# A change to a kernel

A Trainium2 kernel in raw Bass. Each change is traced through the code before it is run; then its result is given, and at the end why.

## The inputs

From the reference program:

~~~python
kernel_name = 'mk_xattn_ffn_d2_seqx_r4_5df01b'
~~~

The reference program's inputs, by name, type and shape:

~~~text
x: float32 [2, 1024, 256]
ctx_1024: float32 [2, 154, 256]
mask_SxS2_fk1: float32 [1024, 154]
L0_xattn_Wq: float32 [256, 256]
L0_xattn_bq: float32 [256]
L0_xattn_Wk: float32 [256, 256]
L0_xattn_bk: float32 [256]
L0_xattn_Wv: float32 [256, 256]
L0_xattn_bv: float32 [256]
L0_ffn_w_router: float32 [16, 256]
L0_ffn_gate_up_proj: float32 [16, 256, 1024]
L0_ffn_down_proj: float32 [16, 512, 256]
L0_ffn_w_gate: float32 [512, 256]
L0_ffn_w_up: float32 [512, 256]
L0_ffn_w_down: float32 [256, 512]
L1_xattn_fm_w: float32 [16, 16]
L1_xattn_fm_b: float32 [16]
L1_xattn_fc_w: float32 [256, 512]
L1_xattn_fc_b: float32 [256]
L1_ffn_centroids: float32 [64, 256]
L1_ffn_expert_biases: float32 [64]
L1_ffn_Ws_up: float32 [256, 128]
L1_ffn_Ws_down: float32 [128, 256]
L1_ffn_W_up: float32 [64, 256, 128]
L1_ffn_W_down: float32 [64, 128, 256]
~~~

## The kernel

This version passes the check below. Parts that the changes do not touch are left out, as marked.

~~~python
import math
from contextlib import ExitStack
import concourse.bass as bass
from concourse import mybir
F32 = mybir.dt.float32
F16 = mybir.dt.float16
I32 = mybir.dt.int32
U32 = mybir.dt.uint32
ALU = mybir.AluOpType
ACT = mybir.ActivationFunctionType
X_AXIS = mybir.AxisListType.X
P = 128
# ... lines 13 to 15 left out
def build(nc, x, ctxT, mask, WqT, bq, Wk, bk, Wv, bv, w_routerT, gate_up, down, w_gateT, w_upT, w_downT,
# ... lines 17 to 19 left out
    NT = TOK // P
# ... lines 21 to 24 left out
    E0, _, F2 = gate_up.shape
# ... lines 26 to 30 left out
    NH = D // HD
    FD = 2 * HD
    HG = P // FD
    NG = NH // HG
    NX0 = 32
    NX1 = 192
    assert NX0 >= E0 - 1 + TOK // P and NX1 >= E1 - 1 + TOK * TOP1 // P
    RING = 8
    GROUPS0, GROUPS1 = NX0 // RING, NX1 // RING
    scaled0 = nc.dram_tensor("scaled0", [TOK, D], F32).ap()
    routed0 = nc.dram_tensor("routed0", [NX0 * P, D], F32).ap()
# ... lines 42 to 52 left out
    with ctx:
# ... lines 54 to 57 left out
        for shared, names in (
# ... lines 59 to 66 left out
            ("counts0_steps", ("rank0", "sel_sum0")),
# ... lines 68 to 87 left out
        for i in range(4):
            LATER[f"sums_in{i}"] = (f"w0_in{i}", 32 * NX0 // 4)
        for i, (name, loads) in enumerate((("ctx_in", NB + 6), ("mask_in", 1), ("ffn0_in", 4), ("small1_in", 6))):
            LATER[f"sums_in{4 + i}"] = (name, 16 * loads)
        for k in range(RING):
            LATER[f"placed{k}"] = (f"rows_in{k}", 16 * GROUPS0)
        for name, before in (("x1T_ps", "x0T_ps"), ("x1T", "x0T"), ("up1_ps", "eg0_ps"), ("w_now", "sg0x"), ("h1T", "e0T"),
                             ("dn1_ps", "dn0"), ("y1_1", "y0")):
            LATER[name] = (before, NX0)
        def S(name):
            name = STEPS[name][0] if name in STEPS else name
            name = LATER[name][0] if name in LATER else name
            if name not in sems:
                sems[name] = ctx.enter_context(nc.semaphore(name))
            return sems[name]
        def nth(name, n):
            if name in LATER:
                return n + LATER[name][1]
            if name not in STEPS:
                return n
            _, step, steps = STEPS[name]
            return n * steps + (step - steps)
        def some(n):
            return not (isinstance(n, int) and n <= 0)
# ... lines 112 to 116 left out
        ones_row = sb("ones_row", [1, P])
# ... lines 118 to 133 left out
        rank = sb("rank", [P, NT, E0])
# ... lines 135 to 140 left out
        base = sb("base", [P, E0])
# ... lines 142 to 146 left out
        token_of = sb("token_of", [P, NX0], I32)
# ... lines 148 to 203 left out
        wr = r(KC, E0)
# ... lines 205 to 218 left out
        key0 = r(NT, E0)
        head_at = r(HG, SL)
        one_lo0 = r(4 * P // 2).bitcast(F16).rearrange("p (k n) -> p k n", k=4)
        one_hi0 = r(4 * NX0 // 2).bitcast(F16).rearrange("p (k n) -> p k n", k=4)
# ... lines 223 to 229 left out
        ofT, oT, inv_wide = r(NG, P), r(NG, P), r(NH, FD)
        th1, hs1T = r(P), r(P)
        yg_even, xn3, xn3T, qf = r(D), r(D), r(KC, P), r(2, NG, P)
        q = carver(Q)
        kbd, vb, vl = q(NB, NH, S2), q(NB, NH, FD), q(NB, NH, FD)
        fcw, wsu, wsd, cen = q(NG, D), q(KC, F1), q(D), q(KC, E1)
        fcb, ebb = q(D), q(E1)
        fm2, fmr, fmc, fmk = q(2, P), q(P), q(1), q(1)
# ... lines 238 to 245 left out
        def bank(b):
            return PS[:, b, :]
        x_t = x.rearrange("(t p) d -> p t d", p=P)
        out_t = out.rearrange("(t p) d -> t p d", p=P)
        block = ctx.enter_context(nc.Block())
        def chunks(a):
            return a.rearrange("(c p) n -> p c n", p=P)
        def tile_loop(eng, body):
            body(0)
            with eng.Fori(1, NT - 1, 1) as t:
                body(t)
            body(NT - 1)
        def group_loop(eng, groups, body):
            body(0)
            with eng.Fori(1, groups - 1, 1) as n:
                body(n)
            body(groups - 1)
        def xn4(t):
            return pay[:, t % PAY, 0:D]
        def yg(u):
            return yg_odd[:, :] if u % 2 else yg_even
        def row(ap, t):
            return ap[:, bass.ts(t, 1), :].rearrange("p a d -> p (a d)")
        @block.sync
        def _(sp):
            for b in range(NB):
                sp.dma_start(cT[:, b], chunks(ctxT[b])).then_inc(S("ctx_in"), 16)
            for dst, src in ((wk, Wk), (wq, WqT), (wv, Wv)):
                sp.dma_start(dst, chunks(src)).then_inc(S("ctx_in"), 16)
            sp.dma_start(bkc, bk).then_inc(S("ctx_in"), 16)
            sp.dma_start(bqc, bq).then_inc(S("ctx_in"), 16)
            sp.dma_start(bvb, bv.partition_broadcast(P)).then_inc(S("ctx_in"), 16)
            sp.dma_start(msk, mask.rearrange("(t p) k -> p t k", p=P)).then_inc(S("mask_in"), 16)
            for dst, src in ((wr, w_routerT), (wg, w_gateT), (wu, w_upT), (wd, w_downT)):
                sp.dma_start(dst, chunks(src)).then_inc(S("ffn0_in"), 16)
            for dst, src in ((fcw, fc_wT), (wsu, Ws_up), (cen, centroidsT)):
                sp.dma_start(dst, chunks(src)).then_inc(S("small1_in"), 16)
            sp.dma_start(wsd, Ws_down).then_inc(S("small1_in"), 16)
            sp.dma_start(fcb, fc_b.partition_broadcast(P)).then_inc(S("small1_in"), 16)
            sp.dma_start(ebb, expert_biases.partition_broadcast(P)).then_inc(S("small1_in"), 16)
            sp.wait_ge(S("zeroed"), 1)
            for h in range(P // HD):
                dst = fm2[HD * h:HD * h + HD, h // HG, FD * (h % HG):FD * (h % HG) + HD]
                sp.dma_start(dst, fm_wT).then_inc(S("fm_in"), 16)
                sp.dma_start(fmr[0:1, HD * h:HD * h + HD], fm_b.rearrange("(a e) -> a e", a=1)).then_inc(S("fm_in"), 16)
            queue1_pads = queue1.rearrange("(e r) d -> r e d", e=E1)[0:P]
            sp.wait_ge(S("pads_made"), 1)
            for t in range(NT):
                sp.wait_ge(S("xs0"), nth("xs0", t + 1))
                sp.dma_start(scaled0[t * P:(t + 1) * P, :], xs0).then_inc(S("xs0_stored"), 16)
                at = slice(t * E1 // NT, (t + 1) * E1 // NT)
                sp.dma_start(queue1_pads[:, at], pads[:, :].unsqueeze(1).broadcast_to([P, E1 // NT, XW])).then_inc(S("pads_in"), 16)
# ... lines 298 to 303 stand in the diff
                gu, dn = expert_w[k % WB]
                sp.dma_start(gu, gate_up[bass.ts(e, 1), :, :].rearrange("a (c p) f -> p (a c) f", p=P)).then_inc(S(f"w0_in{k % WB}"), 16)
                sp.dma_start(dn, down[bass.ts(e, 1), :, :].rearrange("a (c p) f -> p (a c) f", p=P)).then_inc(S(f"w0_in{k % WB}"), 16)
            def out0(n, k):
                sp.wait_ge(S("y0"), n * RING + k + 1)
                sp.dma_start(routed0[bass.ts(n * RING + k, P), :], y0[:, k]).then_inc(S(f"rows_out{k}"), 16)
            def experts0(n):
                for k in range(RING):
                    load0(n, k)
                    if k >= WB:
                        out0(n, k - WB)
                    elif not (isinstance(n, int) and n == 0):
                        out0(n - 1, k + RING - WB)
            group_loop(sp, GROUPS0, experts0)
            for k in range(RING - WB, RING):
                out0(GROUPS0 - 1, k)
            sp.wait_ge(S("y0"), NX0)
            for k in range(RING):
                sp.wait_ge(S(f"rows_out{k}"), 16 * GROUPS0)
            sp.wait_ge(S("setup1_done"), 1)
            EB = 8
            for i in range(2):
                sp.wait_ge(S(f"yg{i}"), 16)
            for e in range(0, E1, EB):
                for c in range(KC):
                    sp.dma_start(w_up1[:, e:e + EB, c], W_up[e:e + EB, c * P:(c + 1) * P].rearrange("e p f -> p e f")).then_inc(S("w1_in"), 16)
            for e in range(0, E1, EB):
                if e == E1 - LATE:
                    sp.wait_ge(S("attention1_done"), 1)
                sp.dma_start(w_dn1[:, e:e + EB], W_down[e:e + EB].rearrange("e f d -> f e d")).then_inc(S("w1_in"), 16)
            for i in range(PAY):
                sp.wait_ge(S(f"queued{i}"), 16 * TOP1 * (NT // PAY))
            sp.wait_ge(S("pads_in"), 16 * NT)
            sp.wait_ge(S("row_of1"), nth("row_of1", 1))
            for j in range(NX1):
                if j % RING == 0:
                    _, at = nc.values_load_multi_w_load_instructions(row_of[0:1, j:j + RING], engines=(sp.engine,), min_val=0, max_val=E1 * QROWS - P,
                                                                     skip_runtime_bounds_check_because="the row names whole tiles of the regions alone")
                k = j % RING
                if j >= RING:
                    sp.wait_ge(S("x1T_ps"), nth("x1T_ps", j - RING + 1))
                    sp.wait_ge(S("w_col"), nth("w_col", j - RING + 1))
                sp.dma_start(g1[:, k, :], queue1[bass.ds(at[k], P), :]).then_inc(S(f"x1_in{k}"), 16)
            for k in range(RING):
                sp.wait_ge(S(f"placed{k}"), nth(f"placed{k}", 16 * (NX1 // RING)))
            for t in range(NT):
                if t >= SUMS:
# ... lines 351 to 362 stand in the diff
            return L == 1 and k % 2 == 1
        def route_vector(dve, key, one_lo, one_hi, E, NX, per, L):
            n = NT * per
            dve.wait_ge(S("count_ps"), nth("count_ps", L + 1))
            dve.tensor_copy(tiles_of[0:E, 0:1], bank(0)[0:E, 0:1]).then_inc(S("count"), 1)
            dve.wait_ge(S("count"), nth("count", L + 1))
            dve.tensor_scalar(small[0:E, 0:NT], step128[0:E, :], tiles_of[0:E, 0:1], 0.0, ALU.is_lt, ALU.add,
                              accum_out=tiles_of[0:E, 1:2]).then_inc(S("ntiles"), 1)
            dve.wait_ge(S("ntiles"), nth("ntiles", L + 1))
            dve.tensor_copy(tiles16[0:E, 0:1], tiles_of[0:E, 1:2]).then_inc(S("tiles"), 1)
            dve.tensor_scalar(tiles16[0:E, 1:1 + P], ones16[0:E, :], tiles_of[0:E, 1:2], None, ALU.mult).then_inc(S("tiles"), 1)
            dve.wait_ge(S("base_ps"), nth("base_ps", L + 1))
            dve.tensor_scalar(base[:, 0:E], bank(1)[:, 0:E], float(P), 1.0, ALU.mult, ALU.add).then_inc(S("base"), 1)
            dve.wait_ge(S("end_ps"), nth("end_ps", L + 1))
            dve.tensor_copy(tiles_of[0:E, 2:3], bank(2)[0:E, 0:1]).then_inc(S("end"), 1)
            dve.wait_ge(S("end"), nth("end", L + 1))
            dve.tensor_scalar(ended[0:E, 0:NX], iota16[0:E, 0:NX], tiles_of[0:E, 2:3], None, ALU.is_ge).then_inc(S("ended"), 1)
            dve.wait_ge(S("base"), L + 1)
            dve.tensor_tensor(key, rank[:, :, 0:E], base[:, 0:E].unsqueeze(1).broadcast_to([P, NT, E]), ALU.add).then_inc(S("key_all"), 1)
            dve.wait_ge(S("key_all"), nth("key_all", L + 1))
            dve.tensor_tensor(key, key, sel[:, :, 0:E], ALU.mult).then_inc(S("key"), 1)
            dve.wait_ge(S("key"), nth("key", L + 1))
            if per == 1:
                dve.tensor_reduce(slots[:, 0:n], key, X_AXIS, ALU.max).then_inc(S("slots"), NT)
            else:
                for t in range(NT):
                    dve.max(slots[:, per * t:per * t + per], key[:, t, :]).then_inc(S("slots"), 1)
            dve.wait_ge(S("row_ps"), nth("row_ps", L + 1))
            dve.tensor_scalar(expert_of[:, 0:NX], bank(3)[0:1, 0:NX], float(E - 1), None, ALU.min).then_inc(S("expert_row"), 1)
            dve.wait_ge(S("slots"), NT * (L + 1))
            dve.tensor_scalar(slot_i[:, 0:n], slots[:, 0:n], -1.0, None, ALU.add).then_inc(S("slot_i"), 1)
            dve.wait_ge(S("slot_i"), nth("slot_i", L + 1))
            dve.tensor_scalar(tmp_i[:, 0:n], slot_i[:, 0:n], 7, None, ALU.arith_shift_right).then_inc(S("hi_i"), 1)
            dve.wait_ge(S("hi_i"), nth("hi_i", L + 1))
            dve.tensor_copy(slot_hi[:, 0:n], tmp_i[:, 0:n]).then_inc(S("hi"), 1)
            dve.wait_ge(S("hi"), nth("hi", L + 1))
            dve.tensor_scalar(slot_lo[:, 0:n], slot_hi[:, 0:n], -float(P), -1.0, ALU.mult, ALU.add).then_inc(S("lo_"), 1)
            dve.wait_ge(S("lo_"), nth("lo_", L + 1))
            dve.tensor_tensor(slot_lo[:, 0:n], slots[:, 0:n], slot_lo[:, 0:n], ALU.add).then_inc(S("lo"), 1)
            dve.wait_ge(S("lo"), nth("lo", L + 1))
            def pair4(i, t=None):
                for k in range(4):
                    m = 4 * i + k
                    if some(NT * L + m - 3):
                        dve.wait_ge(S("pair"), NT * L + m - 3)
                    if not scalar_makes(k, L):
                        dve.tensor_scalar(one_lo[:, k, :], iota16[:, 0:P], slot_lo[:, bass.ts(m, 1)], None, ALU.is_equal).then_inc(S("one_lo"), 1)
                    tok = token_id[:, bass.ts(m if t is None else t, 1)]
                    dve.tensor_scalar(one_hi[:, k, 0:NX], iota16[:, 0:NX], slot_hi[:, bass.ts(m, 1)], tok, ALU.is_equal, ALU.mult).then_inc(S("one_hi"), 1)
            if per == 1:
                pair4(0)
                with dve.Fori(1, n // 4, 1) as i:
                    pair4(i)
            else:
                def tile8(t):
                    pair4(2 * t, t)
                    pair4(2 * t + 1, t)
# ... lines 420 to 422 left out
            if some(NT * L + n):
                dve.wait_ge(S("pair"), NT * L + n)
            dve.tensor_copy(token_of[:, 0:NX], bank(4)[:, 0:NX]).then_inc(S("table"), 1)
        @block.tensor
        def _(pe):
# ... lines 428 to 459 left out
            def scores0(u, b):
# ... lines 461 to 465 left out
                pe.matmul(bank(1)[:, 0:S2], ones_row[:, :], bqk[0:1, b, :], start=False, stop=True).then_inc(S("s0_ps"), 1)
# ... lines 467 to 487 left out
            def logits0(t):
                pe.wait_ge(S("xn2T"), t + 1)
                for c in range(KC):
                    i = pe.matmul(bank(4)[:, D:D + E0], xn2T[:, c, :], wr[:, c, :], start=(c == 0), stop=(c == KC - 1))
# ... lines 492 to 497 left out
                        i = pe.matmul(bank(b)[:, f * P:(f + 1) * P], w[:, c, f * P:(f + 1) * P], xn2T[:, c, :], start=(c == 0), stop=(c == KC - 1))
                i.then_inc(S(name), 1)
            def ranks0(t):
                if some(t):
                    pe.wait_ge(S("x1s"), t)
                pe.wait_ge(S("sel0"), nth("sel0", t + 1))
                if some(t):
                    pe.wait_ge(S("sel_sum0"), nth("sel_sum0", t))
                pe.matmul(bank(7)[:, 0:E0], tri[:, :], row(sel, t)[:, 0:E0], start=True, stop=False)
                pe.matmul(bank(7)[:, 0:E0], ones16[:, :], sel_sum[:, 0:E0], start=False, stop=True).then_inc(S("rank0_ps"), 1)
            def down0(t, half):
                if half == 0:
                    pe.wait_ge(S("h0"), nth("h0", t + 1))
                    pe.wait_ge(S("rank0"), nth("rank0", t + 1))
                for f in range(half * FC0 // 2, (half + 1) * FC0 // 2):
                    i = pe.matmul(bank(7)[:, 0:D], h0[:, f, :], wd[:, f, :], start=(f == 0), stop=(f == FC0 - 1))
                if half == 1:
                    i.then_inc(S("ffn0_ps"), 1)
            pe.wait_ge(S("v0"), 2 * NB)
            pe.wait_ge(S("bqk"), NB)
            pe.wait_ge(S("ffn0_in"), 16 * 4)
            xn1_T(0)
            scores0(0, 0)
            probs0_T(0)
            attend0(0, 0)
            xn1_T(1)
            scores0(1, 0)
            xn2_T(0)
            def ffn_and_next(t, b, b_scores, coming=2):
                logits0(t)
                hidden0(t, wg, 5, "gate0_ps")
                if coming >= 1:
                    probs0_T(t + 1)
                ranks0(t)
                if coming >= 1:
                    attend0(t + 1, b)
                if coming >= 2:
                    xn1_T(t + 2)
                hidden0(t, wu, 6, "up0_ps")
                if coming >= 2:
                    scores0(t + 2, b_scores)
                down0(t, 0)
                if coming >= 1:
                    xn2_T(t + 1)
                down0(t, 1)
            ffn_and_next(0, 0, 0)
            with pe.Fori(1, TPB - 2, 1) as t:
                ffn_and_next(t, 0, 0)
            ffn_and_next(TPB - 2, 0, NB - 1)
# ... lines 547 to 557 stand in the diff
                for g in range(NG):
                    i = pe.matmul(bank(5 + g // 2)[:, (g % 2) * S2:(g % 2 + 1) * S2], fm2[:, g % 2, :], cT[:, b, g // 2, :], start=True, stop=True)
                i.then_inc(S("kf_ps"), 1)
            def value_features(b, g):
                pe.matmul(bank(7)[:, g * P:(g + 1) * P], cT[:, b, g // 2, 0:P], fm2[:, g % 2, :], start=True, stop=False)
                i = pe.matmul(bank(7)[:, g * P:(g + 1) * P], ones_row[:, :], fmr[0:1, :], start=False, stop=True)
                if g == NG - 1:
                    i.then_inc(S("vf_ps"), 1)
            def left_features(b, g):
                pe.matmul(bank(1)[0:SL * HG, g * P:(g + 1) * P], cL[:, b, g // 2, :], fm2[:, g % 2, :], start=True, stop=False)
                i = pe.matmul(bank(1)[0:SL * HG, g * P:(g + 1) * P], ones_row[:, 0:SL * HG], fmr[0:1, :], start=False, stop=True)
                if g == NG - 1:
                    i.then_inc(S("vl_ps"), 1)
            def pair4(i):
                for k in range(4):
# ... lines 573 to 589 stand in the diff
                pe.wait_ge(S(f"rows_in{k}"), 16 * (n + 1))
                if some(j - 1):
                    pe.wait_ge(S("x0T"), j - 1)
                for c in range(KC):
                    i = pe.transpose(bank(4 + p)[:, c * P:(c + 1) * P], g0[:, k, c * P:(c + 1) * P], ident[:, :])
                i.then_inc(S("x0T_ps"), 1)
            def gate_up0(n, k):
                j = n * RING + k
                p = k % 2
                pe.wait_ge(S(f"w0_in{k % WB}"), 32 * (n * (RING // WB) + k // WB + 1))
                pe.wait_ge(S("x0T"), j + 1)
                if some(j - 1):
                    pe.wait_ge(S("e0T"), j - 1)
                for half in range(2):
                    for f in range(FC0):
                        for c in range(KC):
                            at = half * F0 + f * P
                            i = pe.matmul(bank(2 * half + p)[:, f * P:(f + 1) * P], expert_w[k % WB][0][:, c, at:at + P], x0T[:, p, c, :], start=(c == 0), stop=(c == KC - 1))
                    i.then_inc(S("eg0_ps" if half == 0 else "eu0_ps"), 1)
            def expert_down0(n, k):
                j = n * RING + k
                p = k % 2
                pe.wait_ge(S("e0T"), j + 1)
                if some(j - 1):
                    pe.wait_ge(S("y0"), j - 1)
                for f in range(FC0):
                    i = pe.matmul(bank(6 + p)[:, 0:D], e0T[:, p, f, :], expert_w[k % WB][1][:, f, :], start=(f == 0), stop=(f == FC0 - 1))
                i.then_inc(S("dn0"), 1)
            def experts0(n):
                for k in range(RING):
                    gate_up0(n, k)
                    if k + 1 < RING:
                        x0_T(n, k + 1)
                    elif not (isinstance(n, int) and n == GROUPS0 - 1):
                        x0_T(n + 1, 0)
                    if k > 0:
                        expert_down0(n, k - 1)
                    elif not (isinstance(n, int) and n == 0):
                        expert_down0(n - 1, RING - 1)
            pe.wait_ge(S("table"), 1)
            pe.wait_ge(S("expert_row"), 1)
            pe.wait_ge(S("kbd"), NG * HG)
            pe.wait_ge(S("vb"), 1)
            pe.wait_ge(S("vl"), 1)
            x0_T(0, 0)
            group_loop(pe, GROUPS0, experts0)
            expert_down0(GROUPS0 - 1, RING - 1)
            pe.wait_ge(S("sg0x"), NX0)
            pe.wait_ge(S("x0T"), NX0)
            pe.wait_ge(S("y0"), NX0)
            for b in range(1, NB):
                key_features(b)
                for g in range(NG):
                    value_features(b, g)
                for g in range(NG):
                    left_features(b, g)
            pe.wait_ge(S("small1_in"), 16 * 6)
            def xn3_T(u):
                pe.wait_ge(S("xn3"), nth("xn3", u + 1))
                if u >= 2:
                    pe.wait_ge(S("leftT"), NG * (u - 1))
# ... lines 651 to 655 left out
            def features(u):
                pe.wait_ge(S("xn3T"), u + 1)
                if u >= 1:
                    pe.wait_ge(S("leftT"), NG * (u - 1) + 1)
                for g in range(NG):
                    i = pe.matmul(bank(5)[:, g * P:(g + 1) * P], fm2[:, g % 2, :], xn3T[:, g // 2, :], start=True, stop=True)
                i.then_inc(S("qf_ps"), 1)
            def scores1(t, g):
# ... lines 664 to 666 left out
                if some(NG * t + g - 1):
                    pe.wait_ge(S("prob"), NG * t + g - 1)
# ... lines 669 to 672 left out
            def probs1_T(t, g):
                p = g % 2
                n = NG * t + g
# ... lines 676 to 688 left out
            def attend1(t, g):
# ... lines 690 to 693 left out
                pe.wait_ge(S("leftT"), NG * t + g + 1)
                pe.wait_ge(S("probT"), NG * t + g + 1)
# ... lines 696 to 702 left out
            def inv_T(t):
# ... lines 704 to 707 left out
                for g in range(NG):
                    i = pe.transpose(bank(7)[:, g * P:(g + 1) * P], inv_wide[:, HG * g:HG * (g + 1), :].rearrange("p h v -> p (h v)"), ident[:, :])
                i.then_inc(S("invT_ps"), 1)
            def project(t):
                pe.wait_ge(S("of"), t + 1)
                for g in range(NG):
                    i = pe.matmul(bank(7)[:, 0:D], ofT[:, g, :], fcw[:, g, :], start=(g == 0), stop=(g == NG - 1))
# ... lines 715 to 767 left out
            pe.wait_ge(S("kbd"), NB * NG * HG)
# ... lines 769 to 787 left out
            pe.wait_ge(S("sel_total"), 2)
# ... lines 789 to 834 left out
        def _(act):
# ... lines 836 to 841 left out
            for b in range(NB):
                for m in range(KC):
                    act.wait_ge(S("qk_ps"), KC * b + m + 1)
                    act.activation(qk[:, b, m, :], bank(4 + 2 * b + m)[:, 0:S2], ACT.Copy, scale=QS).then_inc(S("qk"), 1)
            for b in range(NB):
                act.wait_ge(S("bqk_ps"), b + 1)
                act.activation(bqk[0:1, b, :], bank(b)[0:1, 0:S2], ACT.Copy, scale=QS).then_inc(S("bqk"), 1)
            def xn1_T(u):
                act.wait_ge(S("xn1T_ps"), nth("xn1T_ps", u + 1))
                if some(u):
                    act.wait_ge(S("s0_ps"), nth("s0_ps", u))
                act.activation(xn1T.rearrange("p c n -> p (c n)"), bank(0)[:, 0:D], ACT.Copy).then_inc(S("xn1T"), 1)
            def probs0(u):
                act.wait_ge(S("nm0"), nth("nm0", u + 1))
                if some(u):
                    act.wait_ge(S("p0T_ps"), nth("p0T_ps", u))
                if some(u):
                    act.wait_ge(S("rinv0"), nth("rinv0", u))
                act.activation(p0.rearrange("p c n -> p (c n)")[:, 0:S2], s0, ACT.Exp, bias=nm0[:, :], accum_out=rsum[:, :]).then_inc(S("p0"), 1)
            def probs0_T(u):
                act.wait_ge(S("p0T_ps"), nth("p0T_ps", u + 1))
                if some(u):
                    act.wait_ge(S("attn0_ps"), nth("attn0_ps", u))
                act.activation(p0T.rearrange("p c n -> p (c n)"), bank(2)[:, 0:2 * P], ACT.Copy).then_inc(S("p0T"), 1)
            def xn2_T(u):
                act.wait_ge(S("xn2T_ps"), nth("xn2T_ps", u + 1))
                if some(u):
                    act.wait_ge(S("up0_ps"), nth("up0_ps", u))
                act.activation(xn2T.rearrange("p c n -> p (c n)"), bank(4)[:, 0:D], ACT.Copy).then_inc(S("xn2T"), 1)
            def score0(t):
                act.wait_ge(S("best0"), nth("best0", t + 1))
                if some(t):
                    act.wait_ge(S("score0"), nth("score0", t))
                act.activation(sg_e[:, 0:1], best[:, 0:1], ACT.Exp, scale=-1.0).then_inc(S("sg0"), 1)
            def gate0(t):
                act.wait_ge(S("gate0_ps"), nth("gate0_ps", t + 1))
                if some(t):
                    act.wait_ge(S("ha0"), nth("ha0", t))
                act.activation(th0, bank(5), ACT.Tanh, scale=0.5).then_inc(S("th0"), 1)
            xn1_T(0)
            probs0(0)
            probs0_T(0)
            xn1_T(1)
            probs0(1)
            xn2_T(0)
            def ffn_and_next(t, coming=2):
                score0(t)
                if coming >= 1:
                    probs0_T(t + 1)
                gate0(t)
                if coming >= 2:
                    xn1_T(t + 2)
                    probs0(t + 2)
                if coming >= 1:
                    xn2_T(t + 1)
            ffn_and_next(0)
# ... lines 898 to 906 stand in the diff
            act.wait_ge(S("fmk"), 1)
            act.wait_ge(S("setup1_zeroed"), 1)
            def key_exps(b):
                act.wait_ge(S("kf_ps"), b + 1)
                for g in range(NG):
                    for h in range(HG):
                        rows = slice(FD * h, FD * h + FD)
                        act.activation(kbd[rows, b, HG * g + h, :], bank(5 + g // 2)[rows, (g % 2) * S2:(g % 2 + 1) * S2], ACT.Exp,
                                       bias=fmk[rows, :]).then_inc(S("kbd"), 1)
            def value_exps(b):
                act.wait_ge(S("vf_ps"), b + 1)
                act.activation(vb[:, b, :, 0:FD], bank(7).rearrange("p (h f) -> p h f", h=NH), ACT.Exp).then_inc(S("vb"), 1)
            def left_exps(b):
                act.wait_ge(S("vl_ps"), b + 1)
                act.activation(vl[0:SL * HG, b, :, 0:FD], bank(1)[0:SL * HG, :].rearrange("p (h f) -> p h f", h=NH), ACT.Exp).then_inc(S("vl"), 1)
            key_exps(0)
            value_exps(0)
            left_exps(0)
            def x0_T(n, k):
                j = n * RING + k
                act.wait_ge(S("x0T_ps"), j + 1)
                if some(j - 1):
                    act.wait_ge(S("eu0_ps"), j - 1)
                act.activation(x0T[:, k % 2].rearrange("p c n -> p (c n)"), bank(4 + k % 2)[:, 0:D], ACT.Copy).then_inc(S("x0T"), 1)
            def silu0(n, k):
                j = n * RING + k
                act.wait_ge(S("eg0_ps"), j + 1)
                if some(j - 1):
                    act.wait_ge(S("e0T"), j - 1)
                act.activation(sg0[:, k % 2], bank(k % 2), ACT.Silu).then_inc(S("sg0x"), 1)
            def experts0(n):
                for k in range(RING):
                    silu0(n, k)
                    if k + 1 < RING:
                        x0_T(n, k + 1)
                    elif not (isinstance(n, int) and n == GROUPS0 - 1):
                        x0_T(n + 1, 0)
            x0_T(0, 0)
            group_loop(act, GROUPS0, experts0)
            def xn3_T(u):
                act.wait_ge(S("xn3T_ps"), nth("xn3T_ps", u + 1))
                if u:
                    act.wait_ge(S("qf_ps"), nth("qf_ps", u))
                act.activation(xn3T.rearrange("p c n -> p (c n)"), bank(5)[:, 0:D], ACT.Copy).then_inc(S("xn3T"), 1)
            def features(u):
                act.wait_ge(S("qf_ps"), nth("qf_ps", u + 1))
                if u >= 2:
                    act.wait_ge(S("s1_ps"), NG * (u - 1))
                act.activation(qf[:, u % 2].rearrange("p g n -> p (g n)"), bank(5), ACT.Exp, bias=fmc).then_inc(S("qf"), 1)
            def probs1(t, g):
                act.wait_ge(S("nmax"), NG * t + g + 1)
                if some(NG * t + g - 1):
                    act.wait_ge(S("leftT_ps"), NG * t + g - 1)
# ... lines 960 to 963 left out
            def probs1_T(t, g):
                act.wait_ge(S("leftT_ps"), NG * t + g + 1)
                if some(NG * t + g - 1):
                    act.wait_ge(S("o_ps"), NG * t + g - 1)
                act.activation(leftT[0:SL * HG, g % 2], bank(5)[0:SL * HG, 0:P], ACT.Copy).then_inc(S("leftT"), 1)
            def xn4_T(t):
                act.wait_ge(S("xn4T_ps"), nth("xn4T_ps", t + 1))
                act.activation(xn4T.rearrange("p c n -> p (c n)"), bank(7)[:, 0:D], ACT.Copy).then_inc(S("xn4T"), 1)
            def oT_out(t):
                act.wait_ge(S("o_ps"), NG * (t + 1))
                if t:
                    act.wait_ge(S("of"), t)
                act.activation(oT.rearrange("p g n -> p (g n)"), bank(6), ACT.Copy).then_inc(S("oT"), 1)
# ... lines 977 to 1016 left out
            def x1_T(j):
                act.wait_ge(S("x1T_ps"), nth("x1T_ps", j + 1))
                act.activation(x1T[:, j % 2].rearrange("p c n -> p (c n)"), bank(j % 2)[:, 0:D], ACT.Copy).then_inc(S("x1T"), 1)
# ... lines 1020 to 1024 left out
            def out_x1(j):
# ... lines 1026 to 1030 left out
                act.activation(y1[:, k], bank(6 + j % 2)[:, 0:D], ACT.Copy, scale=w_col[:, j % AHEAD:j % AHEAD + 1]).then_inc(S("y1_0"), 1)
# ... lines 1032 to 1044 left out
        def _(dve):
            dve.memset(ones16[:, :], 1.0).then_inc(S("dve_const"), 1)
            dve.memset(ones_row[:, :], 1.0).then_inc(S("dve_const"), 1)
# ... lines 1048 to 1082 left out
            def residual1(u):
# ... lines 1084 to 1089 left out
                dve.sem_inc(S("waited_dve"), 1)
                norm_stats(u, "2")
            def norm_stats(t, name):
                dve.bn_stats(stats[:, :], row(X, t)).then_inc(S("stats" + name), 1)
                dve.wait_ge(S("stats" + name), nth("stats" + name, t + 1))
                dve.sem_inc(S("waited_dve"), 1)
# ... lines 1096 to 1105 left out
            def router0(t):
# ... lines 1107 to 1109 left out
                dve.tensor_copy(lg[:, 0:E0], bank(4)[:, D:D + E0]).then_inc(S("lg0"), 1)
# ... lines 1111 to 1113 left out
                dve.sem_inc(S("waited_dve"), 1)
                dve.max(best[:, :], lg[:, 0:E0]).then_inc(S("best0"), 1)
                dve.wait_ge(S("best0"), nth("best0", t + 1))
                dve.sem_inc(S("waited_dve"), 1)
                dve.max_index(best_i[:, :], best[:, :], lg[:, 0:E0]).then_inc(S("best_i0"), 1)
# ... lines 1119 to 1121 left out
                dve.tensor_scalar(row(sel, t)[:, 0:E0], iota16[:, 0:E0], small[:, 0:1], None, ALU.is_equal).then_inc(S("sel0"), 1)
# ... lines 1123 to 1130 left out
            def ranks0(t):
                dve.wait_ge(S("rank0_ps"), nth("rank0_ps", t + 1))
                dve.tensor_copy(row(rank, t)[:, 0:E0], bank(7)[:, 0:E0]).then_inc(S("rank0"), 1)
                dve.tensor_tensor(sel_sum[:, 0:E0], sel_sum[:, 0:E0], row(sel, t)[:, 0:E0], ALU.add).then_inc(S("sel_sum0"), 1)
            def gated0(t):
                dve.wait_ge(S("th0"), nth("th0", t + 1))
                dve.scalar_tensor_tensor(a0, th0, 1.0, bank(5), ALU.add, ALU.mult).then_inc(S("ha0"), 1)
            def hidden0(t):
                dve.wait_ge(S("ha0"), nth("ha0", t + 1))
                dve.wait_ge(S("up0_ps"), nth("up0_ps", t + 1))
                if some(t):
                    dve.wait_ge(S("ffn0_ps"), nth("ffn0_ps", t))
                dve.scalar_tensor_tensor(h0.rearrange("p c n -> p (c n)"), a0, 0.5, bank(6), ALU.mult, ALU.mult).then_inc(S("h0"), 1)
            def shared0(t):
                dve.wait_ge(S("ffn0_ps"), nth("ffn0_ps", t + 1))
                dve.tensor_tensor(row(X, t), row(X, t), bank(7)[:, 0:D], ALU.add).then_inc(S("x1s"), 1)
            norm1(0)
            for b in range(NB):
                dve.wait_ge(S("v_ps"), b + 1)
                dve.tensor_tensor(v0[:, b, 0, :], bank(2 + b)[:, 0:D], bvb, ALU.add).then_inc(S("v0"), 1)
            for b in range(NB):
                dve.wait_ge(S("v_ps"), NB + b + 1)
                dve.tensor_tensor(v0[0:SL, b, 1, :], bank(4 + b)[0:SL, 0:D], bvb[0:SL, :], ALU.add).then_inc(S("v0"), 1)
            dve.wait_ge(S("mask_in"), 16)
            softmax0(0, 0)
            norm1(1)
            stats1(1)
            residual1(0)
            stats1(2)
            softmax0(1, 1)
            norm2(0)
            stats1(3)
            dve.wait_ge(S("rstd1"), 4)
            dve.wait_ge(S("consts"), 1)
            dve.tensor_reduce(head_of[:, :], head_at, X_AXIS, ALU.add).then_inc(S("head_of"), 1)
            def ffn_and_next(t, m, coming=2):
                if coming >= 2:
                    norm1(t + 2)
                router0(t)
                ranks0(t)
                gated0(t)
                if coming >= 1:
                    residual1(t + 1)
                hidden0(t)
                if coming >= 1:
                    norm2(t + 1)
                if coming >= 2:
                    softmax0(t + 2, m)
                shared0(t)
            ffn_and_next(0, 2)
            with dve.Fori(1, TPB - 2, 1) as t:
# ... lines 1182 to 1191 stand in the diff
                i = dve.tensor_scalar(fmv[:, a, :, 1, :], fmv[:, a, :, 0, :], -1.0, None, ALU.mult)
            fmrv = fmr[0:1, :].rearrange("p (h s e) -> p h s e", s=2, e=HD)
            dve.tensor_scalar(fmrv[:, :, 1, :], fmrv[:, :, 1, :], -1.0, None, ALU.mult).then_inc(S("fm_row"), 1)
            for b in range(NB):
# ... lines 1196 to 1201 stand in the diff
                dve.wait_ge(S("head_of"), 1)
                for h in range(HG):
                    own = vl[0:SL * HG, b, :, :].rearrange("p (g h) v -> p g h v", h=HG)[:, :, h, :]
                    dve.tensor_scalar(own, own, head_of[0:SL * HG, h:h + 1], None, ALU.mult).then_inc(S("vl_own"), 1)
            own_left(0)
            def hidden_x0(n, k):
                j = n * RING + k
                p = k % 2
                dve.wait_ge(S("sg0x"), j + 1)
                dve.wait_ge(S("eu0_ps"), j + 1)
                if some(j - 1):
                    dve.wait_ge(S("dn0"), j - 1)
                dve.tensor_tensor(e0T[:, p].rearrange("p c n -> p (c n)"), sg0[:, p], bank(2 + p), ALU.mult).then_inc(S("e0T"), 1)
            def out_x0(n, k):
                j = n * RING + k
                dve.wait_ge(S("dn0"), j + 1)
                if some(16 * n):
                    dve.wait_ge(S(f"rows_out{k}"), 16 * n)
                dve.tensor_copy(y0[:, k], bank(6 + k % 2)[:, 0:D]).then_inc(S("y0"), 1)
            def experts0(n):
                for k in range(RING):
                    hidden_x0(n, k)
                    if k > 0:
                        out_x0(n, k - 1)
                    elif not (isinstance(n, int) and n == 0):
                        out_x0(n - 1, RING - 1)
            group_loop(dve, GROUPS0, experts0)
            out_x0(GROUPS0 - 1, RING - 1)
            def residual2(u):
                dve.wait_ge(S(f"yg{u % 2}"), 16 * (u // 2 + 1))
                dve.tensor_tensor(row(X, u), row(X, u), yg(u), ALU.add).then_inc(S("x2"), 1)
                dve.wait_ge(S("x2"), nth("x2", u + 1))
                dve.sem_inc(S("waited_dve"), 1)
                norm_stats(u, "3")
            def norm3(u):
                if some(u):
                    dve.wait_ge(S("xn3T_ps"), nth("xn3T_ps", u))
                norm_apply(u, "3", xn3)
                dve.wait_ge(S("xn3"), nth("xn3", u + 1))
                dve.tensor_tensor(row(X, u), row(X, u), fcb, ALU.add).then_inc(S("x2b"), 1)
            def softmax1(t, g):
                dve.wait_ge(S("s1_ps"), NG * t + g + 1)
                if some(NG * t + g - 1):
                    dve.wait_ge(S("prob"), NG * t + g - 1)
                src = PS[:, 2 * (g % 2):2 * (g % 2) + 2, 0:2 * S2].rearrange("p b (h k) -> p b h k", h=2)
                dve.tensor_reduce(nmax2[:, g % 2, :].rearrange("p (b h) -> p b h", b=2), src, X_AXIS, ALU.max, negate=True).then_inc(S("nmax"), 1)
            def probs1_T(t, g):
                dve.wait_ge(S("probT_ps"), NG * t + g + 1)
                if some(NG * t + g - 1):
                    dve.wait_ge(S("o_ps"), NG * t + g - 1)
                dve.tensor_copy(probT[:, g % 2].rearrange("p h n -> p (h n)"), bank(4)).then_inc(S("probT"), 1)
            def inverse(t):
                dve.wait_ge(S("prob"), NG * (t + 1))
# ... lines 1255 to 1263 left out
            def residual3(t):
# ... lines 1265 to 1268 left out
                dve.sem_inc(S("waited_dve"), 1)
                dve.bn_stats(stats4[:, :], row(X, t)).then_inc(S("stats4"), 1)
                dve.wait_ge(S("stats4"), nth("stats4", t + 1))
                dve.sem_inc(S("waited_dve"), 1)
# ... lines 1273 to 1280 left out
            def router1(t):
# ... lines 1282 to 1291 left out
                dve.sem_inc(S("waited_dve"), 1)
                dve.max(best[:, :], lg2[:, :]).then_inc(S("best1"), 1)
                dve.wait_ge(S("best1"), nth("best1", t + 1))
                dve.sem_inc(S("waited_dve"), 1)
# ... lines 1296 to 1353 left out
            dve.wait_ge(S("kbd"), NB * NG * HG)
            dve.wait_ge(S("vb"), NB)
            dve.sem_inc(S("setup1_done"), 1)
# ... lines 1357 to 1371 left out
            dve.sem_inc(S("attention1_done"), 1)
            dve.sem_inc(S("sel_total"), 1)
# ... lines 1374 to 1459 left out
        def _(pool):
# ... lines 1461 to 1473 left out
            pool.sem_inc(S("consts"), 1)
# ... lines 1475 to 1485 left out
            pool.sem_inc(S("consts1"), 1)
# ... lines 1487 to 1507 left out
            def gathers(i, L, src, dst, before):
                for s in range(2):
                    n = i * 2 + s
                    for k in range(RING):
                        if some(n * 16 + 16 * (before - 1)):
                            pool.wait_ge(S(f"rows_in{k}"), n * 16 + 16 * (before - 1))
                    pool.tensor_copy(idx8[:, s, :], token_of[:, bass.ts(n, RING)]).then_inc(S(f"idx{L}"), 1)
                    pool.wait_ge(S(f"idx{L}"), n + 1)
                    for k in range(RING):
                        if some(n * RING + k - RING + 1):
                            pool.wait_ge(S(f"x{L}T_ps"), n * RING + k - RING + 1)
                        pool.sem_inc(S("waited_pool"), 1)
                        pool.indirect_dma_start(out=dst[:, k, :], out_offset=None, in_=src,
                                                in_offset=bass.IndirectOffsetOnAxis(ap=idx8[:, s, k:k + 1], axis=0)).then_inc(S(f"rows_in{k}"), 16)
# ... lines 1522 to 1604 left out
~~~

## The check

Each version is built for the chip and then run in the instruction-level simulator with its race detector on. The run must end, and the outputs must be finite and agree with the reference within bounds. A version can fail by a data race, a semaphore race, a deadlock, NaN or inf, wrong values, a read of memory that it has not written, or a refusal by the build. The simulator fills memory that was never written with NaN and refuses most reads of bytes that still belong to an earlier tile.

## Change 1, to the kernel above

~~~diff
--- before.py
+++ after.py
@@ -298,6 +298,8 @@
             sp.wait_ge(S("expert_row"), 1)
             def load0(n, k):
                 j = n * RING + k
+                if isinstance(n, int) and n == 0 and k in (2, 3):
+                    sp.wait_ge(S(f"rows_in{k - 2}"), 16)
                 if some(j - WB + 1):
                     sp.wait_ge(S("dn0"), j - WB + 1)
                 e = sp.value_load(expert_of[0:1, bass.ts(j, 1)], min_val=0, max_val=E0 - 1)
@@ -351,12 +353,14 @@
                     sp.wait_ge(S("final"), t - SUMS + 1)
                 sp.dma_start(sums1[:, t % SUMS], routed1[DUMPS + t * P * TOP1:DUMPS + (t + 1) * P * TOP1, :].rearrange("(p k) d -> p k d", k=TOP1)).then_inc(S(f"sums_in{t % SUMS}"), 16)
             sp.wait_ge(S("out_stored"), 16 * NT)
-        def route_counts(pe, E, NX, L):
+        def route_totals(pe, E, L):
             pe.wait_ge(S("sel_total"), L + 1)
             pe.matmul(bank(0)[0:E, 0:1], sel_sum[:, 0:E], ones16[:, 0:1], start=True, stop=True).then_inc(S("count_ps"), 1)
+        def route_bases(pe, E, L):
             pe.wait_ge(S("tiles"), 2 * (L + 1))
             pe.matmul(bank(1)[:, 0:E], tiles16[0:E, 1:1 + P], tri[0:E, 0:E], start=True, stop=True).then_inc(S("base_ps"), 1)
             pe.matmul(bank(2)[0:E, 0:1], triinc[0:E, 0:E], tiles16[0:E, 0:1], start=True, stop=True).then_inc(S("end_ps"), 1)
+        def route_row(pe, E, NX, L):
             pe.wait_ge(S("ended"), L + 1)
             pe.matmul(bank(3)[0:1, 0:NX], ones16[0:E, 0:1], ended[0:E, 0:NX], start=True, stop=True).then_inc(S("row_ps"), 1)
         def scalar_makes(k, L):
@@ -547,11 +551,9 @@
             with pe.Fori(TPB - 1, NT - 2, 1) as t:
                 ffn_and_next(t, NB - 1, NB - 1)
             ffn_and_next(NT - 2, NB - 1, 0, 1)
+            pe.wait_ge(S("fm_row"), 1)
+            pe.matmul(bank(0)[:, 0:1], fmr[0:1, :], ones_row[0:1, 0:1], start=True, stop=True).then_inc(S("fmc_ps"), 1)
             ffn_and_next(NT - 1, 0, 0, 0)
-            pe.wait_ge(S("x1s"), NT)
-            route_counts(pe, E0, NX0, 0)
-            pe.wait_ge(S("fm_row"), 1)
-            pe.matmul(bank(5)[:, 0:1], fmr[0:1, :], ones_row[0:1, 0:1], start=True, stop=True).then_inc(S("fmc_ps"), 1)
             pe.wait_ge(S("cL"), NB * KC)
             pe.wait_ge(S("fmc"), 1)
             def key_features(b):
@@ -573,17 +575,23 @@
                     pe.wait_ge(S("one_hi"), 4 * i + k + 1)
                     pe.matmul(bank(4)[:, 0:NX0], one_lo0[:, k, :], one_hi0[:, k, 0:NX0], start=(i == 0 and k == 0), stop=(i == NT // 4 - 1 and k == 3)).then_inc(S("pair"), 1)
             key_features(0)
-            pair4(0)
+            pe.wait_ge(S("x1s"), NT)
+            route_totals(pe, E0, 0)
             value_features(0, 0)
-            pair4(1)
             value_features(0, 1)
-            pair4(2)
+            route_bases(pe, E0, 0)
             value_features(0, 2)
-            pair4(3)
+            route_row(pe, E0, NX0, 0)
             value_features(0, 3)
             pe.wait_ge(S("base"), 1)
-            for g in range(NG):
-                left_features(0, g)
+            pair4(0)
+            left_features(0, 0)
+            pair4(1)
+            left_features(0, 1)
+            pair4(2)
+            left_features(0, 2)
+            pair4(3)
+            left_features(0, 3)
             def x0_T(n, k):
                 j = n * RING + k
                 p = k % 2
@@ -898,9 +906,9 @@
             with act.Fori(1, NT - 2, 1) as t:
                 ffn_and_next(t)
             ffn_and_next(NT - 2, 1)
+            act.wait_ge(S("fmc_ps"), 1)
+            act.activation(fmc, bank(0)[:, 0:1], ACT.Copy).then_inc(S("fmc"), 1)
             ffn_and_next(NT - 1, 0)
-            act.wait_ge(S("fmc_ps"), 1)
-            act.activation(fmc, bank(5)[:, 0:1], ACT.Copy).then_inc(S("fmc"), 1)
             act.wait_ge(S("fmc"), 1)
             act.wait_ge(S("log_scale"), 2)
             act.activation(fmk, fmc, ACT.Identity, bias=log_scale[:, :]).then_inc(S("fmk"), 1)
@@ -1182,10 +1190,6 @@
                 ffn_and_next(t, t + 2)
             with dve.Fori(TPB - 2, NT - 2, 1) as t:
                 ffn_and_next(t, t + 2 - TPB)
-            ffn_and_next(NT - 2, 0, 1)
-            ffn_and_next(NT - 1, 0, 0)
-            dve.wait_ge(S("sel_sum0"), nth("sel_sum0", NT))
-            dve.sem_inc(S("sel_total"), 1)
             dve.wait_ge(S("fm_in"), 16 * 2 * (P // HD))
             fmv = fm2.rearrange("p a (h s e) -> p a h s e", s=2, e=HD)
             for a in range(2):
@@ -1196,6 +1200,10 @@
                 for c in range(KC):
                     dst = cL[:, b, c, :].rearrange("p (k h) -> p k h", h=HG)
                     dve.tensor_copy(dst, cT[:, b, c, P:S2].unsqueeze(2).broadcast_to([P, SL, HG])).then_inc(S("cL"), 1)
+            ffn_and_next(NT - 2, 0, 1)
+            ffn_and_next(NT - 1, 0, 0)
+            dve.wait_ge(S("sel_sum0"), nth("sel_sum0", NT))
+            dve.sem_inc(S("sel_total"), 1)
             route_vector(dve, key0, one_lo0, one_hi0, E0, NX0, 1, 0)
             def own_left(b):
                 dve.wait_ge(S("vl"), b + 1)
~~~

### Trace

1. Hunks in order.
- SP `load0`: a wait on `rows_in0`/`rows_in1` >= 16 before loads k=2 and k=3 of group 0.
- `route_counts` becomes `route_totals` (bank 0), `route_bases` (banks 1, 2) and `route_row` (bank 3).
- PE: the `fmc_ps` matmul moves from bank 5 after tile NT-1 to bank 0 between tiles NT-2 and NT-1. The `x1s` wait leaves that spot.
- PE: `key_features(0)` (banks 5, 6) now precedes `x1s`. The route matmuls mix with `value_features` (bank 7), and `pair4` (bank 4) with `left_features` (bank 1).
- ACT: the `fmc` copy reads bank 0 before its tile NT-1.
- DVE: the `fm_in` wait, the `fm2`/`fmr` negation and the `cL` copies move ahead of tiles NT-2 and NT-1.

2. SP wait: can it close a cycle? `group_loop` calls `body(0)` with int 0, so the test holds only there. `w0_in0..3` gives WB = 4, so for k=2,3 `some(j - 3)` is false and no `dn0` wait stands beside it. The Pool gather n=0 waits on `x0T_ps` only if `k - 7 > 0`, never for k=0..7. It needs `token_of`, which comes from DVE's `table`, which needs PE's `pair` 16. None of these needs `w0_in2`. PE's first need of `w0_in2` is `gate_up0(0, 2)`. No cycle.

3. Can a second gather meet that count of 16? A DMA increments piecewise, so two in flight on one semaphore would matter. Gather n=1, k=0 waits `x0T_ps >= 1`, and PE posted that after `wait_ge(rows_in0, 16)`. For k=1 it waits for 2, which follows `rows_in1 >= 16`. So only the first increment can reach 16. Loading `expert_w[2]`, `[3]` later only lengthens the order.

4. DVE moved block: who must have run? `fm_in` is counted to its full total, 16 * 2 * (P // HD). SP issues those DMAs after `zeroed` and before any `xs0` wait, so they do not depend on tile NT-2. The `cL` copies read `cT`. DVE already passed `v_ps`, and the V projections behind it read the context data, so `ctx_in` is behind them. `fm_row` is on the last negation of a FIFO engine and precedes DVE tile NT-2, so PE finds it without waiting in a circle.

5. Does writing `cL` early overwrite a live buffer? Its declaration is in omitted lines, and the old position was after DVE tile NT-1. No printed line shows an alias; this stays unproved. `fm2` and `fmr` already hold their DMA contents from the start, so their lifetime does not grow downwards.

6. PE `fmc_ps` into bank 0: is the old data there consumed? The last writer is `xn1_T(NT-1)`, issued in PE tile NT-3. ACT's read of bank 0 posts `xn1T`, which the scores of tile NT-1 need; then come p0, `p0T`, attention, `residual1(NT-1)`, `norm2(NT-1)`, and PE's `xn2_T(NT-1)` inside tile NT-2. That transpose needs `xn2`, so the whole chain, including any score or attention bank, has been read before the new matmul. Operands `fmr[0:1, :]` and `ones_row[0:1, 0:1]` are the former ones, K=1, N=1, output in PSUM: legal.

7. ACT blocks on `fmc_ps` before tile NT-1. Does PE need ACT's tile NT-1 work to get there? PE tile NT-2 uses `p0T` of NT-1 and `xn2T`-side work; ACT gives `probs0_T(NT-1)`, `gate0(NT-2)` and `xn2_T(NT-1)` in its own tile NT-2, all before the wait. `down0(NT-2)` needs `h0` and `rank0` from DVE, fed by `th0` and `sg0` already issued. Open.

8. While ACT reads bank 0, PE tile NT-1 writes banks 4, 5, 6 and 7. The next bank 0 write is `route_totals`, after `pe.wait_ge(S("fmc"), 1)`. Collision is closed by that wait.

9. `key_features(0)` before `x1s`: banks 5 and 6. Readers of bank 5 are ACT `gate0(NT-1)` and DVE `gated0(NT-1)`; of bank 6, DVE `hidden0(NT-1)`. PE's `down0(NT-1, 0)` waits `h0` for NT-1, and `hidden0` waited `ha0`, which waited `th0`. All three reads have completed. The old `x1s` wait was not needed for these banks.

10. Bank 7: `shared0(NT-1)` reads it and posts `x1s`. `value_features(0, 0)` comes after `wait_ge(x1s, NT)`. Closed. Banks 1, 2, 3 and 4 (scores, p0T, attention, logits) are read before that count by DVE order and step 6's chain, and their first new writers are also behind `x1s`.

11. Route order: `count_ps`, `base_ps`, `end_ps`, `row_ps` keep their order on PE, so step-shared semaphores read through `nth` keep their counts. `fm_row`, `fmc_ps`, `fmc`, `cL`, `tiles`, `ended`, `base` are waited by raw counts, which argues against a shared step. DVE runs count, ntiles, tiles, base, end, ended with no need of value features; PE supplies each next bank. Bank 1: DVE's `base` read completes before PE's retained `wait_ge(base, 1)`, then `left_features` writes it.

12. `pair4` against `left_features`: the bank 4 group starts at i=0, k=0 and stops at i=3, k=3, so NT = 16. The matmuls between use bank 1 with `start=True`. The Trainium skill's PSUM page states that this clears bits of its own bank only, so bank 4's sums survive. Within bank 1 each start/stop pair is adjacent, and earlier groups are finished. DVE m=4 waits `pair >= 1`, supplied by `pair4(0)`, before any left work. Middle trip m=8 waits 5, from `pair4(1)`. Last, DVE waits 16, from `pair4(3)`. No left matmul waits on DVE at that point, since `cL` was passed.

13. Early `kf_ps`: ACT `key_exps(0)` may run before `shared0(NT-1)`, still after `fmk` and `setup1_zeroed`. It reads banks 5, 6 and writes `kbd`, while the outstanding DVE work touches bank 7 and X. `x0_T(0, 0)` still follows `table`, `kbd`, `vb`, `vl`, so banks 4 to 7 and 1 are drained. `key0` and the one-hot buffers are written after `count_ps`, itself after the matmuls of PE tile NT-1 and after `x1s`.

14. Removed name `route_counts`: is it called for layer 1? The printed layer 1 line is a bare `pe.wait_ge(S("sel_total"), 2)`, a wait which the helper would have made itself, so layer 1 seems written inline. The lines after it are omitted.

15. Weighing: no printed line leads to a fault. The riskiest new access is the bank 0 `fmc` matmul and its ACT read, closed below by the `xn2` chain and above by the `fmc` wait. Next is the early bank 5/6 write, closed by `h0`. The unseen placement of `cL` and unseen callers of the old helper leave some doubt. The forecast is a pass.

Verdict before the run: it passes the check (chance of passing: 83 in 100).

### Result

The version passed the check. It also gave the right result on a Trainium2 chip.

## Why change 1 passed

A near version deadlocked:

~~~text
DeadlockException: Deadlock detected!
simulate(): machine quiescent with 41 timeline(s) still parked — deadlock:
  core 0 I-10037: parked on SemWait { wait: SyncWait { sync_type: semaphore, id: 167, ant_name: Some("fmc_ps"), wait_mode: sem_ge_imm, wait_value: Some(1), wait_reg: None }, receive_overhead_ns: 8 }
  core 0 I-13011: parked on SemWait { wait: SyncWait { sync_type: semaphore, id: 162, ant_name: Some("ffn0_psum"), wait_mode: sem_ge_imm, wait_value: Some(76), wait_reg: None }, receive_overhead_ns: 11 }
[cut]
~~~

From that version to this one:

~~~diff
--- before.py
+++ after.py
@@ -1191,8 +1191,4 @@
             with dve.Fori(TPB - 2, NT - 2, 1) as t:
                 ffn_and_next(t, t + 2 - TPB)
-            ffn_and_next(NT - 2, 0, 1)
-            ffn_and_next(NT - 1, 0, 0)
-            dve.wait_ge(S("sel_sum0"), nth("sel_sum0", NT))
-            dve.sem_inc(S("sel_total"), 1)
             dve.wait_ge(S("fm_in"), 16 * 2 * (P // HD))
             fmv = fm2.rearrange("p a (h s e) -> p a h s e", s=2, e=HD)
@@ -1205,4 +1201,8 @@
                     dst = cL[:, b, c, :].rearrange("p (k h) -> p k h", h=HG)
                     dve.tensor_copy(dst, cT[:, b, c, P:S2].unsqueeze(2).broadcast_to([P, SL, HG])).then_inc(S("cL"), 1)
+            ffn_and_next(NT - 2, 0, 1)
+            ffn_and_next(NT - 1, 0, 0)
+            dve.wait_ge(S("sel_sum0"), nth("sel_sum0", NT))
+            dve.sem_inc(S("sel_total"), 1)
             route_vector(dve, key0, one_lo0, one_hi0, E0, NX0, 1, 0)
             def own_left(b):
~~~

The delicate place is PE's new `pe.wait_ge(S("fm_row"), 1)` between tiles NT-2 and NT-1. DVE posts `fm_row` once, on the negation of `fmrv[:, :, 1, :]`. In this version that block stands before `ffn_and_next(NT - 2, 0, 1)` on DVE. It needs only `fm_in`, which SP starts after `zeroed` and before its `xs0` waits. PE therefore gets `fm_row` without tile NT-1, posts `fmc_ps`, and ACT passes `act.wait_ge(S("fmc_ps"), 1)`.

The near version kept the block after both final DVE tiles. DVE's tile NT-1 needs PE's logits and gate matmuls of that tile. PE stood at `fm_row`, which DVE would post only after that tile. The message's first entry is parked on `fmc_ps` >= 1. It names no engine, but the only printed wait on that semaphore is ACT's. The second entry waits for `ffn0_psum` >= 76. With NT = 16, five steps sharing one semaphore would give 15 * 5 + 1, the first step of tile NT-1. That is likely DVE's wait in `router0`; the step table is not printed and the message names no engine.

The deciding rule comes from the code: a wait must not stand before work that its own increment needs.

The trace in hindsight. The forecast was right. Step 4 decided it: `fm_row` is posted ahead of DVE tile NT-2, "so PE finds it without waiting in a circle". Recounts agree: NT = 16; DVE waits `pair` >= 1 at m=4 and 5 at m=8; gather n=1, k=0 waits `x0T_ps` >= 1.

Step 7 ended "Open" and was never closed by name; its own facts with step 4 close it, and the run confirms it. Step 15 ranked bank 0 as the riskiest place and left out this ordering, the one that broke the near version.

Step 5 (where `cL` lives), step 6 (left-out score and transpose waits), step 4 on `ctx_in` and step 14 (layer 1 inline) rested on left-out lines. The pass in the simulator and the right result on the chip leave no fault seen there.

To carry over. When a wait is hoisted between two tiles on PE and ACT, find the one increment that meets it and check that the posting engine issues it before its own work that needs the later tile.
